# A change to a kernel

A Trainium2 kernel in Tile for eight cores. Each change is traced through the code before it is run; then its result is given, and at the end why.

## The inputs

From the reference program:

~~~python
kernel_name = 'mk_xattn_ffn_d1_seqx_r2_36c7b2'
~~~

The reference program's inputs, by name, type and shape, before any split over the cores:

~~~text
x: bfloat16 [32, 100, 512]
ctx_1024: bfloat16 [32, 722, 512]
L0_xattn_WQ: bfloat16 [512, 512]
L0_xattn_WK: bfloat16 [512, 512]
L0_xattn_WV: bfloat16 [512, 512]
L0_xattn_Wfc: bfloat16 [512, 512]
L0_xattn_bfc: bfloat16 [512]
L0_ffn_gate_w: bfloat16 [16, 512]
L0_ffn_Wg: bfloat16 [16, 1024, 512]
L0_ffn_Wu: bfloat16 [16, 1024, 512]
L0_ffn_Wd: bfloat16 [16, 512, 1024]
L0_ffn_Ws_g: bfloat16 [1024, 512]
L0_ffn_Ws_u: bfloat16 [1024, 512]
L0_ffn_Ws_d: bfloat16 [512, 1024]
~~~

## The kernel

This version passes the check below.

~~~python
import concourse.bass as bass
import concourse.tile as tile
from concourse import mybir
from concourse.masks import make_identity
from concourse.replica_groups import get_cc_xor_peer_info
BF = mybir.dt.bfloat16
F32 = mybir.dt.float32
ALU = mybir.AluOpType
ACT = mybir.ActivationFunctionType
AX = mybir.AxisListType.X
P = 128
NB = 4
T = 100
D = 512
DC = D // P
H = 16
DK = 32
E = 16
EL = 2
F = 1024
FC = F // P
CAP = 12
NT = NB * T
R = 8
SL = NB * CAP
NEG = -1e30
GROUP = [list(range(8))]
SEGS = [(0, 0, 0, 12, 0), (1, 0, 12, 4, 0), (1, 1, 0, 8, 4), (2, 1, 8, 8, 0), (2, 2, 0, 4, 8), (3, 2, 4, 12, 0)]
BLOCKS = {0: [0], 1: [0, 1], 2: [1, 2], 3: [2]}
def input_shard_spec():
    ax = ("core_a", "core_b", "hbm")
    return {
        "x": (ax, None, None),
        "ctx_1024": (ax, None, None),
        "L0_ffn_Wg": (ax, None, None),
        "L0_ffn_Wu": (ax, None, None),
        "L0_ffn_Wd": (ax, None, None),
    }
def kernel(tc, ins, outs):
    nc = tc.nc
    out = outs[0]
    x, ctx = ins["x"], ins["ctx_1024"]
    from contextlib import ExitStack
    es = ExitStack()
    with es:
        cp = es.enter_context(tc.tile_pool(name="const", bufs=1))
        wp = es.enter_context(tc.tile_pool(name="wts", bufs=1))
        ap = es.enter_context(tc.tile_pool(name="acts", bufs=1))
        sp = es.enter_context(tc.tile_pool(name="small", bufs=4))
        tp = es.enter_context(tc.tile_pool(name="tmp", bufs=3))
        att = ExitStack()
        aw = att.enter_context(tc.tile_pool(name="att", bufs=1))
        at = att.enter_context(tc.tile_pool(name="attmp", bufs=2))
        pp = es.enter_context(tc.tile_pool(name="ps", bufs=3, space=bass.MemoryType.PSUM))
        def ps(tag, shape, dt=F32):
            return pp.tile(shape, dt, name="ps_" + tag, tag=tag, bufs={"s": 2, "t": 2, "m": 2, "d": 2}[tag])
        xt = aw.tile([T, NB, D], BF, name="xt")
        ct = aw.tile([T, NB, D], BF, name="ct")
        bfc = cp.tile([T, D], BF, name="bfc")
        gw = cp.tile([E, D], BF, name="gw")
        for g in range(2):
            bs = slice(2 * g, 2 * g + 2)
            nc.sync.dma_start(out=xt[:, bs, :], in_=x[bs, :, :].rearrange("b t d -> t b d"))
            nc.scalar.dma_start(out=ct[:, bs, :], in_=ctx[bs, 0:T, :].rearrange("b t d -> t b d"))
        def wload(name, src, rows, cols, wp=wp):
            t = wp.tile([P, cols // P, rows], BF, name=name)
            nc.sync.dma_start_transpose(out=t[:], in_=src)
            return t
        nc.scalar.dma_start(out=gw[:], in_=ins["L0_ffn_gate_w"][:, :])
        wk = aw.tile([P, DC, D], BF, name="wk")
        for g in range(2):
            os_ = slice(g * D // 2, (g + 1) * D // 2)
            nc.sync.dma_start_transpose(out=wk[:, :, os_], in_=ins["L0_xattn_WK"][os_, :])
        wq = wload("wq", ins["L0_xattn_WQ"][:, :], D, D, aw)
        wv = wload("wv", ins["L0_xattn_WV"][:, :], D, D, aw)
        nc.scalar.dma_start(out=bfc[:], in_=ins["L0_xattn_bfc"][:].unsqueeze(0).to_broadcast([T, D]))
        wfc = wload("wfc", ins["L0_xattn_Wfc"][:, :], D, D, aw)
        wsg = wload("wsg", ins["L0_ffn_Ws_g"][:, :], F, D)
        wsu = wload("wsu", ins["L0_ffn_Ws_u"][:, :], F, D)
        wsd = wload("wsd", ins["L0_ffn_Ws_d"][:, :], D, F)
        wg, wu, wd = [], [], []
        for e in range(EL):
            wg.append(wload("wg%d" % e, ins["L0_ffn_Wg"][e, :, :], F, D))
            wu.append(wload("wu%d" % e, ins["L0_ffn_Wu"][e, :, :], F, D))
        for e in range(EL):
            wd.append(wload("wd%d" % e, ins["L0_ffn_Wd"][e, :, :], D, F))
        zero = cp.tile([P, D], BF, name="zero")
        nc.vector.memset(zero[:].bitcast(F32), 0.0)
        ident = cp.tile([P, P], BF, name="ident")
        make_identity(nc, ident[:])
        mask = cp.tile([T, T], F32, name="mask")
        nc.gpsimd.memset(mask[:], 0.0)
        nc.gpsimd.affine_select(out=mask[:], in_=mask[:], compare_op=ALU.is_ge, fill=NEG, base=0,
                                pattern=[[-1, T]], channel_multiplier=1)
        nhalf = cp.tile([T, NB], F32, name="nhalf")
        nc.vector.memset(nhalf[:], -0.5)
        onesP = cp.tile([P, T], F32, name="onesP")
        nc.vector.memset(onesP[:], 1.0)
        def stats(src, mv):
            st = sp.tile([T, 6], F32, name="st")
            nc.vector.bn_stats(st[:], src)
            nc.vector.bn_aggr(mv, st[:])
        def rstd_of(var, r, n):
            nc.gpsimd.tensor_scalar(r, var, 1e-5, None, op0=ALU.add)
            nc.gpsimd.tensor_tensor(r, r, nhalf[:, :n], op=ALU.pow)
        man = ExitStack()
        man.enter_context(tc.manual_schedule(engines={mybir.EngineType.PE, mybir.EngineType.DVE, mybir.EngineType.Activation,
                                             mybir.EngineType.Pool}))
        kz = aw.tile([P, DC, 4, NT], BF, name="kz")
        for o in range(DC):
            (nc.vector if o < 2 else nc.gpsimd).memset(kz[:, o, :, :].bitcast(F32), 0.0)
        va = aw.tile([T, NB, H, DK + 1], BF, name="va")
        nc.gpsimd.memset(va[:, :, :, DK:DK + 1], 1.0)
        identf = cp.tile([P, P], F32, name="identf")
        make_identity(nc, identf[:])
        kT = aw.tile([P, DC, NT], BF, name="kT")
        qT = aw.tile([P, DC, NT], BF, name="qT")
        xT = aw.tile([P, DC, NT], BF, name="xT")
        cT = aw.tile([P, DC, NT], BF, name="cT")
        def warm(n, tag="s"):
            pz = ps(tag, [P, D])
            for _ in range(n):
                nc.tensor.matmul(pz[:], zero[:, 0:P], zero[:], start=True, stop=True)
        warm(8)
        for b in range(NB):
            pc = ps("t", [P, DC, T], BF)
            for c in range(DC):
                nc.tensor.transpose(pc[:, c, :], ct[:, b, c * P:(c + 1) * P], ident[:T, :T])
            nc.scalar.copy(cT[:, :, b * T:(b + 1) * T], pc[:])
        mv1 = cp.tile([T, NB, 2], F32, name="mv1")
        rs1 = []
        def kz_copy(o):
            for i in range(4):
                s = slice(32 * i, 32 * i + 32)
                nc.vector.tensor_copy(kz[s, o, i, :], kT[s, o, :])
        def stats1(g):
            for b in (2 * g, 2 * g + 1):
                stats(xt[:, b, :], mv1[:, b, :])
            r = sp.tile([T, 2], F32, name="rstd2")
            rstd_of(mv1[:, 2 * g:2 * g + 2, 1], r[:], 2)
            rs1.append(r)
        def norm1(b):
            xn = at.tile([T, H, DK], BF, name="xn" if b < 2 else "yn")[:].rearrange("p h k -> p (h k)")
            nc.vector.tensor_scalar(xn, xt[:, b, :], mv1[:, b, 0:1], rs1[b // 2][:, b % 2:b % 2 + 1],
                                    op0=ALU.subtract, op1=ALU.mult)
            return xn
        def tr1(b, xn):
            px = ps("t", [P, DC, T], BF)
            for c in range(DC):
                nc.tensor.transpose(px[:, c, :], xn[:, c * P:(c + 1) * P], ident[:T, :T])
            (nc.scalar.copy if b % 2 else nc.vector.tensor_copy)(xT[:, :, b * T:(b + 1) * T], px[:])
        pvs = {}
        def st_v(b, half):
            if half == 0:
                pvs[b] = ps("d", [T, D])
            pv = pvs[b]
            for c in (2 * half, 2 * half + 1):
                nc.tensor.matmul(pv[:], cT[:, c, b * T:(b + 1) * T], wv[:, c, :], start=c == 0, stop=c == DC - 1)
        def st_vc(b):
            nc.scalar.copy(va[:, b, :, 0:DK], pvs[b][:].rearrange("p (h k) -> p h k", k=DK))
        gwT = cp.tile([P, DC, E], F32, name="gwT")
        gsum = cp.tile([T, E], F32, name="gsum")
        pg = ps("d", [P, DC, E], BF)
        for c in range(DC):
            nc.tensor.transpose(pg[:, c, :], gw[:, c * P:(c + 1) * P], ident[:E, :E])
        stats1(0)
        stats1(1)
        nc.vector.tensor_copy(gwT[:], pg[:])
        xn = [norm1(b) for b in range(NB)]
        for o in range(DC):
            pk = ps("m", [P, NT])
            for c in range(DC):
                nc.tensor.matmul(pk[:], wk[:, c, o * P:(o + 1) * P], cT[:, c, :], start=c == 0, stop=c == DC - 1)
            nc.scalar.copy(kT[:, o, :], pk[:])
            if o in (1, 2):
                tr1(2 * o - 2, xn[2 * o - 2])
                tr1(2 * o - 1, xn[2 * o - 1])
        for o in range(DC):
            kz_copy(o)
        for o in range(DC):
            pq = ps("m", [P, NT])
            for c in range(DC):
                nc.tensor.matmul(pq[:], wq[:, c, o * P:(o + 1) * P], xT[:, c, :], start=c == 0, stop=c == DC - 1)
            nc.scalar.mul(qT[:, o, :], pq[:], DK ** -0.5)
        x1 = ap.tile([T, NB, D], F32, name="x1")
        for b in range(2):
            nc.gpsimd.tensor_tensor(x1[:, b, :], xt[:, b, :], bfc[:], op=ALU.add)
        jv = cp.tile([T, CAP], F32, name="jv")
        nc.gpsimd.iota(jv[:], pattern=[[1, CAP]], base=1, channel_multiplier=0, allow_small_or_imprecise_dtypes=True)
        wmat = ap.tile([T, NB, 2, EL, R, 16], BF, name="wmat")
        nc.gpsimd.memset(wmat[:].rearrange("p b k e r i -> p (b k e r i)").bitcast(F32), 0.0)
        hh = ap.tile([T, NB, D], BF, name="hh")
        hT = ap.tile([P, DC, NT], BF, name="hT")
        lg = ap.tile([T, NB, E], F32, name="lg")
        NU = 2 * NB
        pex, pTs, yns, yTs, zs, rsb = {}, {}, {}, {}, {}, {}
        sps, negs = {}, {}
        def st_s(j):
            b, o = divmod(j, 4)
            bs = slice(b * T, (b + 1) * T)
            s_ps = ps("s", [T, 4, T])
            if j >= 7:
                nc.tensor.matmul(s_ps[:], zero[:, 0:T], zero[:, 0:4 * T], start=True, stop=True)
            nc.tensor.matmul(s_ps[:], qT[:, o, bs], kz[:, o, :, bs], start=True, stop=True)
            sps[j] = s_ps
        def st_m(j):
            s_ps = sps.pop(j)
            nm = sp.tile([T, 4], F32, name="nm")
            neg = at.tile([T, 4, T], F32, name="neg", bufs=4)
            for i in range(4):
                nc.vector.tensor_tensor_reduce(neg[:, i, :], s_ps[:, i, :], mask[:], -1.0, 3e38, op0=ALU.add,
                                               op1=ALU.min, accum_out=nm[:, i:i + 1])
            if j < 4 * NB - 1:
                nc.gpsimd.tensor_tensor(neg[:], neg[:], nm[:].unsqueeze(2).to_broadcast([T, 4, T]), op=ALU.subtract)
            negs[j] = neg, nm
        def st_e(j):
            b, o = divmod(j, 4)
            if o == 0:
                pex[b] = at.tile([T, H, T], BF, name="pex")
            neg, nm = negs.pop(j)
            if j < 4 * NB - 1:
                nc.scalar.activation(pex[b][:, 4 * o:4 * o + 4, :], neg[:], ACT.Exp, scale=-1.0)
            else:
                for i in range(4):
                    nc.scalar.activation(pex[b][:, 4 * o + i, :], neg[:, i, :], ACT.Exp, bias=nm[:, i:i + 1], scale=-1.0)
        def st_b(b, g):
            if g == 0:
                pTs[b] = at.tile([T, H, T], BF, name="pT")
            pt = ps("t", [T, 8, T], BF)
            for h in range(8):
                nc.tensor.transpose(pt[:, h, :], pex[b][:, 8 * g + h, :], ident[:T, :T])
            (nc.scalar.copy if 2 * b + g < NU - 2 else nc.vector.tensor_copy)(pTs[b][:, 8 * g:8 * g + 8, :], pt[:])
        pys = {}
        def st_c(b, g):
            if g == 0:
                yns[b] = at.tile([T, H, DK], BF, name="yn")
            pys[b, g] = py = ps("m", [T, 8, DK + 1])
            for h in range(8):
                nc.tensor.matmul(py[:, h, :], pTs[b][:, 8 * g + h, :], va[:, b, 8 * g + h, :], start=True, stop=True)
        def st_cd(b, g):
            py = pys.pop((b, g))
            ri = sp.tile([T, 8], F32, name="ri")
            nc.vector.reciprocal(ri[:], py[:, :, DK])
            nc.vector.tensor_tensor(yns[b][:, 8 * g:8 * g + 8, :], py[:, :, 0:DK],
                                    ri[:].unsqueeze(2).to_broadcast([T, 8, DK]), op=ALU.mult)
        def st_d0(b, halves=(0, 1)):
            if halves[0] == 0:
                yTs[b] = ps("d", [P, DC, T], BF), at.tile([P, DC, T], BF, name="yT")
            pyT, yT = yTs[b]
            ynf = yns[b][:].rearrange("p h k -> p (h k)")
            cs = slice(2 * halves[0], 2 * halves[-1] + 2)
            for c in range(DC)[cs]:
                nc.tensor.transpose(pyT[:, c, :], ynf[:, c * P:(c + 1) * P], ident[:T, :T])
            nc.vector.tensor_copy(yT[:, cs, :], pyT[:, cs, :])
        def st_res(b, tag):
            rsb[b] = ps(tag, [T, D])
            nc.tensor.matmul(rsb[b][:], ident[:T, :T], xt[:, b, :], start=True, stop=False)
            nc.tensor.matmul(rsb[b][:], ident[:T, :T], bfc[:], start=False, stop=False)
        def st_fc(b):
            if b < 2:
                rsb[b] = ps("d", [T, D])
            for c in range(DC):
                nc.tensor.matmul(rsb[b][:], yTs[b][1][:, c, :], wfc[:, c, :], start=b < 2 and c == 0, stop=c == DC - 1)
        def st_x1(b):
            if b < 2:
                nc.vector.tensor_tensor(x1[:, b, :], rsb[b][:], x1[:, b, :], op=ALU.add)
            else:
                nc.scalar.copy(x1[:, b, :], rsb[b][:])
        mv2 = cp.tile([T, NB, 2], F32, name="mv2")
        r2 = cp.tile([T, NB], F32, name="r2")
        def st_stat(b):
            stats(x1[:, b, :] if b < 2 else rsb[b][:], mv2[:, b, :])
            rstd_of(mv2[:, b, 1:2], r2[:, b:b + 1], 1)
        nb2 = cp.tile([T, NB], F32, name="nb2")
        def st_nb(b):
            nc.gpsimd.tensor_scalar(nb2[:, b:b + 1], mv2[:, b, 0:1], r2[:, b:b + 1], -1.0, op0=ALU.mult, op1=ALU.mult)
        def st_ln(b):
            nc.scalar.activation(hh[:, b, :], x1[:, b, :], ACT.Identity, bias=nb2[:, b:b + 1], scale=r2[:, b:b + 1])
        def st_x1T(b, tag):
            pxT = ps(tag, [P, DC, T])
            for c in range(DC):
                nc.tensor.transpose(pxT[:, c, :], x1[:, b, c * P:(c + 1) * P], identf[:T, :T])
            zs[b] = at.tile([P, DC, T], F32, name="x1T", bufs=2)
            nc.scalar.copy(zs[b][:], pxT[:])
        def st_lg(b, tag):
            pgl = ps(tag, [T, E])
            for c in range(DC):
                nc.tensor.matmul(pgl[:], zs[b][:, c, :], gwT[:, c, :], start=c == 0, stop=c == DC - 1)
            rsb[b] = pgl
        def st_lgd(b):
            nc.vector.scalar_tensor_tensor(lg[:, b, :], gsum[:], mv2[:, b, 0:1], rsb[b][:], op0=ALU.mult, op1=ALU.subtract)
        def st_hT(b):
            ph = ps("t", [P, DC, T], BF)
            for c in range(DC):
                nc.tensor.transpose(ph[:, c, :], hh[:, b, c * P:(c + 1) * P], ident[:T, :T])
            nc.scalar.copy(hT[:, :, b * T:(b + 1) * T], ph[:])
        def st_gsum():
            pg = ps("d", [T, E])
            for c in range(DC):
                nc.tensor.matmul(pg[:], onesP[:], gwT[:, c, :], start=c == 0, stop=c == DC - 1)
            return pg
        hs = ap.tile([P, FC, NT], BF, name="hs")
        todo = [(pair, f, i) for pair in range(2) for f in range(FC) for i in range(2)]
        pend_a, pend_d, cur = [], [], {}
        def up_pe(n):
            for _ in range(min(n, len(todo))):
                pair, f, i = todo.pop(0)
                ts = slice(pair * 2 * T, pair * 2 * T + 2 * T)
                fs = slice(f * P, (f + 1) * P)
                if i == 0:
                    cur[0] = ps("sm"[f % 2], [P, 2, 2 * T])
                gu = cur[0]
                w = (wsg, wsu)[i]
                for c in range(DC):
                    nc.tensor.matmul(gu[:, i, :], w[:, c, fs], hT[:, c, ts], start=c == 0, stop=c == DC - 1)
                if i:
                    pend_a.append((hs[:, f, ts], gu))
        def up_act(n):
            for _ in range(min(n, len(pend_a))):
                dst, gu = pend_a.pop(0)
                ga = tp.tile([P, 2 * T], BF, name="gs", bufs=5)
                nc.scalar.activation(ga[:], gu[:, 0, :], ACT.Gelu)
                pend_d.append((dst, ga, gu))
        def up_dve(n):
            for _ in range(min(n, len(pend_d))):
                dst, ga, gu = pend_d.pop(0)
                nc.vector.tensor_tensor(dst, ga[:], gu[:, 1, :], op=ALU.mult)
        def up_pool(n):
            for _ in range(min(n, len(pend_a))):
                up_act(1)
                dst, ga, gu = pend_d.pop(0)
                ub = tp.tile([P, 2 * T], BF, name="ub", bufs=2)
                nc.scalar.copy(ub[:], gu[:, 1, :])
                nc.gpsimd.tensor_tensor(dst, ga[:], ub[:], op=ALU.mult)
        def up(n):
            for _ in range(n):
                up_pe(2)
                up_act(1)
                up_dve(1)
        st_s(0)
        for k in range(NU):
            b, odd = divmod(k, 2)
            st_s(2 * k + 1)
            st_m(2 * k)
            if k >= 1:
                st_e(2 * k - 1)
            if 1 <= k <= NB:
                st_vc(k - 1)
            if k < NB:
                st_v(k, 0)
            if k >= 5 and odd:
                st_d0(b - 2)
            if k >= 6 and not odd:
                st_x1(b - 3)
            if k < NU - 1:
                st_s(2 * k + 2)
            if k == 4:
                pgs = st_gsum()
            if k == 7:
                st_lg(0, "d")
            if k >= 2:
                st_c((k - 2) // 2, odd)
            if k < NB:
                st_v(k, 1)
            if k >= 3:
                st_cd((k - 3) // 2, (k - 3) % 2)
            if k >= 6 and not odd:
                st_x1T(b - 3, "d")
            st_m(2 * k + 1)
            if k == 4:
                nc.vector.tensor_copy(gsum[:], pgs[:])
            if k == 7:
                lg0 = sp.tile([T, E], F32, name="lg0", bufs=1)
                nc.vector.tensor_copy(lg0[:], rsb[0][:])
            st_e(2 * k)
            if k >= 1:
                st_b((k - 1) // 2, (k - 1) % 2)
            if k >= 5 and odd:
                st_fc(b - 2)
        st_e(2 * NU - 1)
        st_cd(2, 1)
        st_c(3, 0)
        st_res(2, "s")
        st_x1(1)
        st_b(3, 1)
        st_d0(2)
        st_cd(3, 0)
        st_x1T(1, "d")
        st_fc(2)
        st_c(3, 1)
        st_x1(2)
        st_cd(3, 1)
        st_stat(0)
        st_nb(0)
        st_d0(3)
        st_res(3, "t")
        st_stat(1)
        st_nb(1)
        st_stat(2)
        st_fc(3)
        st_ln(0)
        st_x1(3)
        st_stat(3)
        st_x1T(2, "m")
        rsb[0] = lg0
        st_lgd(0)
        st_hT(0)
        st_lg(1, "m")
        st_ln(1)
        st_x1T(3, "d")
        st_lgd(1)
        st_lg(3, "s")
        st_lg(2, "d")
        st_lgd(3)
        st_lgd(2)
        st_hT(1)
        st_nb(2)
        st_nb(3)
        st_ln(2)
        nc.vector.tensor_tensor(lg[:], lg[:], r2[:].unsqueeze(2).to_broadcast([T, NB, E]), op=ALU.mult)
        m = sp.tile([T, NB], F32, name="m")
        nc.vector.tensor_reduce(m[:], lg[:], axis=AX, op=ALU.min)
        nc.vector.tensor_tensor(lg[:], lg[:], m[:].unsqueeze(2).to_broadcast([T, NB, E]), op=ALU.subtract)
        ex = ap.tile([T, NB, E], F32, name="ex")
        nc.scalar.activation(ex[:], lg[:], ACT.Exp, scale=-1.0)
        up_pe(6)
        sm = sp.tile([T, NB], F32, name="sm")
        nc.vector.tensor_reduce(sm[:], ex[:], axis=AX, op=ALU.add)
        rs = sp.tile([T, NB], F32, name="rs")
        nc.vector.reciprocal(rs[:], sm[:])
        sc = ap.tile([T, NB, E], F32, name="sc")
        nc.vector.tensor_tensor(sc[:], ex[:], rs[:].unsqueeze(2).to_broadcast([T, NB, E]), op=ALU.mult)
        NE = NB * E
        pst = ps("t", [NE, T])
        nc.tensor.transpose(pst[:], sc[:].rearrange("p b e -> p (b e)"), identf[:T, :T])
        scT = ap.tile([NE, T], F32, name="scT")
        nc.vector.tensor_copy(scT[:], pst[:])
        m8a = sp.tile([NE, 8], F32, name="m8a")
        nc.vector.max(m8a[:], scT[:])
        sc2 = ap.tile([NE, T], F32, name="sc2")
        nc.vector.match_replace(sc2[:], m8a[:], scT[:], -1.0)
        up_pe(2)
        up_pool(2)
        up_pe(4)
        st_ln(3)
        up_pool(1)
        m8b = sp.tile([NE, 8], F32, name="m8b")
        nc.vector.max(m8b[:], sc2[:])
        maskT = ap.tile([NE, T], F32, name="maskT")
        nc.vector.tensor_scalar(maskT[:], scT[:], m8b[:, 3:4], None, op0=ALU.is_ge)
        posT = ap.tile([NE, T], F32, name="posT")
        nc.vector.tensor_tensor_scan(posT[:], onesP[:NB * E, :], maskT[:], 0.0, op0=ALU.mult, op1=ALU.add)
        mposT = ap.tile([NE, T], BF, name="mposT")
        nc.vector.tensor_tensor(mposT[:], posT[:], maskT[:], op=ALU.mult)
        pmp = ps("t", [T, NE], BF)
        nc.tensor.transpose(pmp[:], mposT[:], ident[:NE, :NE])
        st_hT(2)
        up_pe(2)
        up_pool(1)
        st_hT(3)
        oh = ap.tile([T, NB, E, CAP], BF, name="oh")
        snd = ap.tile([P, R, EL, DC, NB, CAP], BF, name="snd")
        rcv = ap.tile([P, R, EL, DC, SL], BF, name="rcv")
        for b in range(NB):
            nc.vector.tensor_tensor(oh[:, b, :, :], pmp[:, b * E:(b + 1) * E].unsqueeze(2).to_broadcast([T, E, CAP]),
                                    jv[:].unsqueeze(1).to_broadcast([T, E, CAP]), op=ALU.is_equal)
        for b in range(NB):
            for c2 in range(2):
                pd = ps("td"[c2], [P, 2, E * CAP])
                for c in range(2):
                    cc_ = 2 * c2 + c
                    nc.tensor.matmul(pd[:, c, :], hh[:, b, cc_ * P:(cc_ + 1) * P],
                                     oh[:, b, :, :].rearrange("p e j -> p (e j)"), start=True, stop=True)
                dst = snd[:, :, :, 2 * c2:2 * c2 + 2, b, :].rearrange("p s e c j -> p c (s e) j")
                src = pd[:].rearrange("p c (s j) -> p c s j", j=CAP)
                if c2 or b == 3:
                    nc.scalar.copy(dst, src)
                else:
                    nc.vector.tensor_copy(dst, src)
            if b % 2:
                up_pe(2)
        up_act(2)
        up_dve(2)
        att.close()
        fp = es.enter_context(tc.tile_pool(name="ffn", bufs=1))
        flat = rcv[:].rearrange("p r e c s -> p r (e c s)")
        with tc.collective(replica_groups=GROUP, shared_outs=[flat], sems=1) as cc:
            (sem0,) = cc.sems
            cc.remote_dma_broadcast_einops(flat, snd[:].rearrange("p r e c b j -> p r (e c b j)"),
                                           remote_sem=sem0, rearrange="R p S f -> S p R f")
            wT = ap.tile([P, EL, 6, T], BF, name="wT")
            blk = {}
            n = 0
            for b in range(NB):
                for kk, k in enumerate(BLOCKS[b]):
                    blk[(b, k)] = n
                    n += 1
            for (b, k, i0, ni, j0) in SEGS:
                kk = BLOCKS[b].index(k)
                for e in range(EL):
                    nc.gpsimd.tensor_tensor(
                        wmat[:, b, kk, e, :, i0:i0 + ni],
                        oh[:, b, :, j0:j0 + ni].rearrange("p (r e) j -> p e r j", e=EL)[:, e, :, :],
                        sc[:, b, :].rearrange("p (r e) -> p e r", e=EL)[:, e, :].unsqueeze(2).to_broadcast([T, R, ni]),
                        op=ALU.mult)
            up_act(4)
            up_dve(4)
            up(2 * FC)
            assert not todo and not pend_a and not pend_d
            for e in range(EL):
                pw = ps("t", [P, 6, T], BF)
                for (b, k), n in blk.items():
                    kk = BLOCKS[b].index(k)
                    nc.tensor.transpose(pw[:, n, :], wmat[:, b, kk, e, :, :].rearrange("p r i -> p (r i)"), ident[:T, :T])
                nc.vector.tensor_copy(wT[:, e, :, :], pw[:])
            man.close()
            cc.wait_inc(sem0, 16, acquire=[rcv[:]])
        eos = [fp.tile([P, EL, D], BF, name="eos%d" % k) for k in range(3)]
        eor = [fp.tile([P, EL, D], BF, name="eor%d" % k) for k in range(3)]
        pieces = [(0, 0, D), (1, 0, D), (2, 0, 256), (2, 256, D), (3, 0, 256), (3, 256, D)]
        fin = [fp.tile([T, hi - lo], BF, name="fin%d_%d" % (b, lo)) for b, lo, hi in pieces]
        gat = [fp.tile([T, R, hi - lo], BF, name="gat%d_%d" % (b, lo)) for b, lo, hi in pieces]
        shared = [t[:] for t in eor] + [t[:] for t in gat]
        with tc.collective(replica_groups=GROUP, shared_outs=shared, sems=4 + len(pieces)) as cc:
            sem = list(cc.sems)
            def expert_up(e, k0, k1):
                nk = k1 - k0
                n = R * 16 * nk
                for f in range(FC):
                    fs = slice(f * P, (f + 1) * P)
                    g_ps, u_ps = ps("s", [P, n]), ps("m", [P, n])
                    for o_ps, w in ((g_ps, wg[e]), (u_ps, wu[e])):
                        for c in range(DC):
                            nc.tensor.matmul(o_ps[:], w[:, c, fs], rcv[:, :, e, c, 16 * k0:16 * k1],
                                             start=c == 0, stop=c == DC - 1)
                    ga = tp.tile([P, NT], BF, name="ga")
                    nc.scalar.activation(ga[:, :n], g_ps[:], ACT.Gelu)
                    nc.vector.tensor_tensor(
                        he[e][:, f, k0:k1, :, :].rearrange("p k r i -> p r k i"),
                        ga[:, :n].rearrange("p (r k i) -> p r k i", r=R, k=nk),
                        u_ps[:].rearrange("p (r k i) -> p r k i", r=R, k=nk), op=ALU.mult)
            def shared_down(b, po, cols):
                for f in range(FC):
                    nc.tensor.matmul(po[:, cols], hs[:, f, b * T:(b + 1) * T], wsd[:, f, cols], start=f == 0,
                                     stop=b < 2 and f == FC - 1)
            he = [fp.tile([P, FC, 3, R, 16], BF, name="he%d" % e) for e in range(EL)]
            def shared(b):
                po = ps("d", [T, D])
                shared_down(b, po, slice(0, D))
                nc.vector.tensor_tensor(x1[:, b, :], po[:], x1[:, b, :], op=ALU.add)
            def expert_down(k):
                for e in range(EL):
                    pe2 = ps("t", [P, D])
                    for f in range(FC):
                        nc.tensor.matmul(pe2[:], he[e][:, f, k, :, :].rearrange("p r i -> p (r i)"), wd[e][:, f, :],
                                         start=f == 0, stop=f == FC - 1)
                    if e:
                        nc.scalar.copy(eos[k][:, e, :], pe2[:])
                    else:
                        nc.vector.tensor_copy(eos[k][:, e, :], pe2[:])
                cc.remote_dma_broadcast_einops(
                    eor[k][:].rearrange("p e d -> p (e d)"), eos[k][:].rearrange("p e d -> p (e d)"),
                    remote_sem=sem[k], rearrange="R (S p) f -> S (R p) f")
                cc.wait_inc(sem[k], 16, acquire=[eor[k][:]])
            ov = out.rearrange("(r b) t d -> b t r d", b=NB)
            pos = {}
            def combine(q):
                b, cols = pieces[q][0], slice(*pieces[q][1:])
                if b < 2:
                    pos[q] = ps("d", [T, D])
                last = (BLOCKS[b][-1], EL - 1)
                first = (BLOCKS[b][0], 0)
                for k in BLOCKS[b]:
                    for e in range(EL):
                        nc.tensor.matmul(pos[q][:, cols], wT[:, e, blk[(b, k)], :], eor[k][:, e, cols],
                                         start=b < 2 and (k, e) == first, stop=(k, e) == last)
                nc.vector.tensor_tensor(fin[q][:], pos[q][:, cols], x1[:, b, cols], op=ALU.add)
                peers = [get_cc_xor_peer_info(r, xor_bit=r) for r in range(1, R)]
                total = sum(bin(p.peer_dma_mask).count("1") for p in peers)
                for arm in tc.SwitchCoreId([mybir.EngineType.Pool, mybir.EngineType.SP, mybir.EngineType.Activation], n=128):
                    r = arm.logical % R
                    if r:
                        peer = get_cc_xor_peer_info(arm.logical, xor_bit=r)
                        cc.remote_dma(gat[q][:, r, :], fin[q][:], remote_sem=sem[3 + q], pid=peer.peer_pid,
                                      routing_id=peer.peer_routing_id, dma_engine_mask=peer.peer_dma_mask, local_sem=sem[-1])
                        if q == len(fin) - 1:
                            cc.wait_inc(sem[-1], len(fin) * bin(peer.peer_dma_mask).count("1"),
                                        acquire_for_writing=[f[:] for f in fin], block_collective=True)
                    else:
                        nc.scalar.dma_start(out=ov[b][:, 0, cols], in_=fin[q][:])
                        cc.wait_inc(sem[3 + q], total, acquire=[gat[q][:]])
                        nc.sync.dma_start(out=ov[b][:, 1:R, cols], in_=gat[q][:, 1:R, :])
            shared(0)
            for e in range(EL):
                expert_up(e, 0, 2)
            expert_down(0)
            expert_down(1)
            shared(1)
            expert_up(0, 2, 3)
            combine(0)
            combine(1)
            expert_up(1, 2, 3)
            expert_down(2)
            man2 = ExitStack()
            man2.enter_context(tc.manual_schedule(engines={mybir.EngineType.PE, mybir.EngineType.DVE}))
            for q, tag in zip(range(2, 6), "smdm"):
                pos[q] = ps(tag, [T, D])
                shared_down(pieces[q][0], pos[q], slice(*pieces[q][1:]))
                if q == 3:
                    combine(2)
                if q >= 3:
                    combine(q)
            man2.close()
~~~

## The check

Each version is built for the chip and then run in the instruction-level simulator with its race detector on. The run must end, and the outputs must be finite and agree with the reference within bounds. A version can fail by a data race, a semaphore race, a deadlock, NaN or inf, wrong values, a read of memory that it has not written, or a refusal by the build. The simulator fills memory that was never written with NaN and refuses most reads of bytes that still belong to an earlier tile. Tile gives a tile its slot at its first write; tiles of one tag take their slots in the order in which the code first writes them, while other ready work may be reordered; a deadlock over slots is found when the kernel is built.

## Change 1, to the kernel above

~~~diff
--- before.py
+++ after.py
@@ -380,43 +380,45 @@
         st_e(2 * NU - 1)
         st_cd(2, 1)
         st_c(3, 0)
+        st_x1(1)
+        st_d0(2)
+        st_b(3, 1)
         st_res(2, "s")
-        st_x1(1)
-        st_b(3, 1)
-        st_d0(2)
         st_cd(3, 0)
         st_x1T(1, "d")
+        st_c(3, 1)
+        st_cd(3, 1)
         st_fc(2)
-        st_c(3, 1)
         st_x1(2)
-        st_cd(3, 1)
+        st_d0(3)
+        st_res(3, "t")
         st_stat(0)
         st_nb(0)
-        st_d0(3)
-        st_res(3, "t")
         st_stat(1)
         st_nb(1)
         st_stat(2)
         st_fc(3)
+        st_x1(3)
         st_ln(0)
-        st_x1(3)
         st_stat(3)
         st_x1T(2, "m")
         rsb[0] = lg0
         st_lgd(0)
+        st_lg(1, "m")
+        st_x1T(3, "d")
+        st_ln(1)
+        st_lgd(1)
         st_hT(0)
-        st_lg(1, "m")
-        st_ln(1)
-        st_x1T(3, "d")
-        st_lgd(1)
-        st_lg(3, "s")
-        st_lg(2, "d")
+        st_lg(2, "s")
+        st_hT(1)
+        st_lg(3, "d")
+        up_pe(2)
+        st_lgd(2)
         st_lgd(3)
-        st_lgd(2)
-        st_hT(1)
         st_nb(2)
         st_nb(3)
         st_ln(2)
+        up_pe(2)
         nc.vector.tensor_tensor(lg[:], lg[:], r2[:].unsqueeze(2).to_broadcast([T, NB, E]), op=ALU.mult)
         m = sp.tile([T, NB], F32, name="m")
         nc.vector.tensor_reduce(m[:], lg[:], axis=AX, op=ALU.min)
~~~

### Trace

1. Hunks in diff order.
 - After `st_c(3, 0)`: `st_x1(1)`, `st_d0(2)` and `st_b(3, 1)` now precede `st_res(2, "s")`. PSUM tags d, t, s.
 - `st_c(3, 1)` and `st_cd(3, 1)` move before `st_fc(2)`. Tag m, `yns[3]`.
 - `st_d0(3)` and `st_res(3, "t")` move before `st_stat(0)`. Tags d, t.
 - `st_x1(3)` moves before `st_ln(0)`.
 - The router part: `st_lg(1, "m")`, `st_x1T(3, "d")` and `st_ln(1)` are reordered, `st_hT(0)` comes later, `st_lg(2)` takes s, and `st_lg(3)` takes d.
 - Two new `up_pe(2)` calls. Tags s, m, plus `todo`, `pend_a` and `cur`.

2. Does attention data still precede its readers? `st_d0(2)` reads `yns[2]`, completed by the `st_cd(2, 1)` above it. `st_c(3, 1)` reads `pTs[3]`, second half from `st_b(3, 1)` earlier. `st_d0(3)` follows `st_cd(3, 1)`. `st_fc(2)` follows both `st_res(2, "s")` and `st_d0(2)`. All producers come first.

3. Slots in the moved part, two per tag.
 - d: loop end leaves `st_lg(0,"d")` (copied to `lg0`) and `st_fc(1)` (read by `st_x1(1)`). `st_d0(2)` takes the first and `st_x1T(1,"d")` the second. `st_d0(3)` follows pyT(2)'s copy, `st_x1T(3,"d")` follows the copy of x1T(1), and `st_lg(3,"d")` follows pyT(3)'s copy.
 - t: `st_res(3,"t")` follows the copies of `st_b(3,0)`; `st_hT(0)` reuses `st_b(3,1)`; `st_hT(1)` reuses res 3, last read by `st_stat(3)`.
 - m: `st_x1T(2,"m")` and `st_lg(1,"m")` reuse c(3,0) and c(3,1), both drained by `st_cd`.
 - SBUF `x1T`, bufs=2: `st_x1T(3)` reuses `zs[1]`, whose reader `st_lg(1)` is issued earlier.
 Each release here is issued ahead of the reuse.

4. Is `rsb` mixed up by the new router order? `st_lgd(1)` reads `rsb[1]` after `st_lg(1)`; `st_lgd(2)` and `st_lgd(3)` follow both `st_lg` calls. `st_stat(2)` and `st_stat(3)` read the old `rsb` before it is rebound. The names hold.

5. Can the first new `up_pe(2)` read `hT`? Pair 0 needs columns of b=0 and b=1; `st_hT(0)` and `st_hT(1)` precede it. f0 on s reuses res 2, last read by `st_stat(2)`. The data is there.

6. Now the count of up tiles. One `up_pe(2)` makes one f, on `"sm"[f % 2]`. The order is: new f0 (s); new f1 (m); `up_pe(6)` f2 (s), f3 (m), f4 (s); `up_pe(2)` f5 (m); `up_pool(2)` drains f0, f1; `up_pe(4)` f6 (s), f7 (m); `st_ln(3)`; `up_pool(1)` drains f2; then the pmp transpose, `st_hT(2)`, `up_pe(2)`, and `up_pool(1)`, which drains f3.

7. f4 needs a third s tile while f0 and f2 are live. Does that block for ever? The release of f0 is its Gelu and `nc.scalar.copy(ub...)` on Activation, after `ex`. `ex` waits only on VectorE work for `lg`, not on f4. So TensorE waits and then proceeds. f5 likewise waits for f1's two Activation reads, which also need nothing from f5 on. Reuse ahead of the release in program order is not itself fatal.

8. f6 needs f2's release, the Gelu and copy of the first `up_pool(1)`, after `st_ln(3)`. `st_ln(3)` needs x1, r2 and nb2, all earlier. The third `ub` needs Pool's multiply of f0. These move.

9. f7 needs an m slot while f3 and f5 are live. Who frees f3? The second `up_pool(1)`: `nc.scalar.activation(ga[:], gu[:, 0, :], ACT.Gelu)` and the `ub` copy. Ahead of them on Activation stands `st_hT(2)`'s `nc.scalar.copy(hT[:, :, b * T:(b + 1) * T], ph[:])`. That copy needs the `nc.tensor.transpose(ph[:, c, :], ...)` of b=2, which stand on TensorE behind f7. `man.enter_context(tc.manual_schedule(engines={...PE, DVE, Activation, Pool}))` is still open until `man.close()`, so neither queue is reordered. f5 is drained later still. TensorE f7 → Activation Gelu f3 → Activation hT(2) copy → TensorE hT(2) transposes → f7: a cycle.

10. Was the cycle there before? Previously `up_pe(4)` made f4 and f5, needing f0 and f1, both drained by `up_pool(2)` just above. `up_pe(2)` after `st_hT(2)` made f6, needing f2, drained already. The two added calls shift every tile by two with no drain added.

11. Weighing: the reorderings close, and `assert not todo` would still hold since the later calls use up the rest. The slot cycle at f7 involves only fixed queues, so it occurs on every schedule. The forecast is a deadlock over the m slots of PSUM, expected to be found at build.

Verdict before the run: it deadlocks (chance of passing: 4 in 100).

### Result

The version deadlocked.

~~~text
concourse.bass_interp.DeadlockException: Deadlock detected!
Tile ps_m_990 (needed by I-991, InstMatmult from kernel.py::315) is waiting for a slot of tag 'm' of pool 'ps' (bufs=2); all of that tag's slots are held by ps_m_930, ps_m_962.
If the tiles on a line above must be live at the same time, raise bufs= for their tag or give some of them another tag.
Core 0, ins I-992, InstMatmult from kernel.py::315 deadlocked waiting for instruction I-991, InstMatmult from kernel.py::315 to start in instruction I-992
Core 0, ins I-993, InstMatmult from kernel.py::315 deadlocked waiting for instruction I-992, InstMatmult from kernel.py::315 to start in instruction I-993
Core 0, ins I-998, InstMatmult from kernel.py::315 deadlocked waiting for instruction I-997, InstMatmult from kernels/tile_own_0
~~~

## Trying a fix

Step 9 found this cycle: `ps_m_990`, first written by I-991, is f7; `ps_m_930` and `ps_m_962` are f3 and f5. Cutting `up_pe(6)` to `up_pe(2)` absorbs the two added calls, and also stops pair 1's first tile from reading `hT` before `st_hT(3)` writes it.

~~~diff
--- before.py
+++ after.py
@@ -426,5 +426,5 @@
         ex = ap.tile([T, NB, E], F32, name="ex")
         nc.scalar.activation(ex[:], lg[:], ACT.Exp, scale=-1.0)
-        up_pe(6)
+        up_pe(2)
         sm = sp.tile([T, NB], F32, name="sm")
         nc.vector.tensor_reduce(sm[:], ex[:], axis=AX, op=ALU.add)
~~~

After the cut call f0 to f2 are issued, as in the passing kernel, so f4, f5 and f6 again follow the drains of f0, f1 and f2, and f7 comes after f3's drain and `st_hT(3)`. Early f0 and f1 use slots freed by `st_stat(2)` and the copy of x1T(2). The remaining risk is a hidden slot fault in the reordered attention tail; its releases recount as earlier than their reuses. Chance of passing: 90 in 100.

The patched version passed the check.

The run confirms that one smaller call cures the fault for the check; the patched version was not run on a chip. Both added calls and every reordering stay, but the batch after `ex` shrinks from three tiles to one. By the code, dropping the `up_pe(4)` ahead of `st_ln(3)` would also restore the later counts; no run tested it. The early read of `hT` is likewise from the code: the build stopped first.

## Why change 1 failed

The deciding rule, from the code and the message, is that a slot must be freed by work that does not wait, even through another engine's queue, for work queued behind its requester. Before the change, f7 was made in the `oh` loop, after the second `up_pool(1)` had drained f3, and after `st_hT(3)`.

On a chip. The build stops while the instructions are being ordered, so no program exists and nothing reaches a chip.

The trace in hindsight. The forecast of a deadlock was right, and by the real cause; steps 9 and 10 decided it. The recount agrees with steps 6 to 10: 2 + 2 + 6 + 2 = 12 units before `up_pool(2)`, so f0 to f5, against 8 in the first kernel and in the patched version. Step 7's point that a reuse ahead of its release is not itself fatal is consistent with the message, whose stall is on m at a later tile.

Step 5 checks `hT` for pair 0 only. By the same count, the `up_pe(2)` after `st_hT(2)` would have made the first tile of pair 1 before `st_hT(3)` wrote the columns of b=3. No run showed this, as the deadlock came first. The patched version leaves the reorderings in place and passes, so they are harmless in that check.

To carry over. When calls that fill a tag with few slots are added under a fixed schedule, recount tiles made against tiles drained at every later call, and check that the data each shifted tile reads is written by then. For each tile that must wait, follow back the queue of the drain that frees its slot, to see whether anything there needs work behind that tile.
